# A change to a kernel

A Trainium2 kernel in raw Bass. Each change is traced through the code before it is run; then its result is given, and at the end why.

## The inputs

From the reference program:

~~~python
kernel_name = 'mk_gnn_resnorm_d2_gnn_r64_2f5480'
~~~

The reference program's inputs, by name, type and shape:

~~~text
x: float32 [50000, 128]
src: int32 [12500]
dst: int32 [12500]
edge_attr_128: float32 [12500, 128]
edge_type_8: int32 [12500]
L0_gnn_W_node: float32 [128, 128]
L0_gnn_b_node: float32 [128]
L0_gnn_W_edge: float32 [128, 128]
L0_gnn_b_edge: float32 [128]
L0_gnn_W_msg: float32 [128, 128]
L0_gnn_b_msg: float32 [128]
L1_gnn_W: float32 [2, 8, 128, 128]
L1_gnn_att_q: float32 [2, 128, 1]
L1_gnn_att_k: float32 [2, 128, 1]
L1_gnn_bias: float32 [2, 128]
~~~

## The kernel

This version passes the check below. Parts that the changes do not touch are left out, as marked.

~~~python
from contextlib import ExitStack
import concourse.bass as bass
from concourse import mybir
ALU = mybir.AluOpType
ACT = mybir.ActivationFunctionType
AX = mybir.AxisListType
F32 = mybir.dt.float32
BF16 = mybir.dt.bfloat16
I32 = mybir.dt.int32
U8 = mybir.dt.uint8
P = 128
EPS = 1e-5
SLOPE = 0.2
BIG = 1.0e30
SKIP = 1.0e6
G = 7
class Tally:
    def __init__(self, eng, sem):
        self.eng, self.sem, self.n = eng, sem, 0
    def of(self, ins):
        ins.then_inc(self.sem, 1)
        self.n += 1
        return ins
    def wait(self):
        self.eng.wait_ge(self.sem, self.n)
    def step(self, ins):
        self.of(ins)
        self.wait()
def graph_layers(nc, x, src, dst, ea, typ, w_node, b_node, w_edge, b_edge, w_msg, b_msg, w_rel, att_q,
                 att_k, bias, out):
    N, D = x.shape
    E = src.shape[0]
    R = w_rel.shape[1]
    TL = -(-E // P)
    TL += -TL % G
    NG = TL // G
    EP = P * TL
    FULL = E // TL
    REST = E - FULL * TL
    assert D == P and FULL == P - 1 and 0 < REST < TL and TL <= P
    BR = 6
    BC = N // P // BR
    BREM = N - BC * BR * P
    assert BREM <= P and (N // P) % BR == 0
    SLOTS = 4
    K_A = 1
    REST_STEPS = BC + 1 - K_A - 4 * NG
    HEAD = [REST_STEPS // 2, REST_STEPS - REST_STEPS // 2]
    K_H = [K_A + 2 * NG, K_A + 2 * NG + HEAD[0] + NG]
    K_M = [K_H[j] + HEAD[j] for j in range(2)]
    assert REST_STEPS >= 0 and NG % 2 == 0
    HOLD, HELD = NG // 2 - 1, NG // 2 + 2
    GD = G * D
    x1_table = nc.dram_tensor("x1_table", (EP, D), F32).ap()
    h1_table = nc.dram_tensor("h1_table", (EP, D), F32).ap()
    src_cols = nc.dram_tensor("src_cols", (TL, P), F32).ap()
    typ_cols = nc.dram_tensor("typ_cols", (TL, P), U8).ap()
    with ExitStack() as ctx:
        def sb(name, shape, dt=F32):
            return ctx.enter_context(nc.sbuf_tensor(name, shape, dt))
        def sem(name):
            return ctx.enter_context(nc.semaphore(name))
        xs = sb("xs", [P, TL, D])
        ysz = sb("ysz", [P, TL + 1, D])
        xd = sb("xd", [P, TL, D])
        work = sb("work", [P, 2, GD])
        stage = sb("stage", [P, SLOTS * BR * D])
        mats = sb("mats", [P, TL * R])
        hot = sb("hot", [P, TL, R], U8)
        tmpk = sb("tmpk", [P, G, R])
        opT = sb("opT", [P, 2, GD])
        typB = sb("typB", [P, TL, P], U8)
        wr = sb("wr", [P, R, D])
# ... lines 74 to 92 left out
        cols = {n: sb("c_" + n, [P, TL]) for n in
                ("same", "next", "pre", "suf", "rcp", "typ", "src1", "lg", "fm", "m", "t0")}
        colbf = sb("colbf", [P, 2, TL + 1], BF16)
        st = sb("st", [P, 2, 2 * BR, 6])
# ... lines 97 to 100 left out
        nm = sb("nm", [P, 2, 2 * BR])
        st7 = sb("st7", [P, G, 6])
        sm7 = sb("sm7", [P, G, 2])
        df7 = sb("df7", [P, G])
# ... lines 105 to 107 left out
        ps_y = ctx.enter_context(nc.psum_tensor("ps_y", [P, 2, 1024], F32))
        ps_t = ctx.enter_context(nc.psum_tensor("ps_t", [P, 1024], F32))
        ps_k = ctx.enter_context(nc.psum_tensor("ps_k", [P, 512], F32))
        ps_s = ctx.enter_context(nc.psum_tensor("ps_s", [P, 512], F32))
        ident = identS[:, 1:P + 1]
        ys = ysz[:, 1:TL + 1, :]
        same, nxt, pre, suf, rcp = (cols[n] for n in ("same", "next", "pre", "suf", "rcp"))
        typF, src1, lg, fm, mx, t0 = (cols[n] for n in ("typ", "src1", "lg", "fm", "m", "t0"))
        scr = xd[:, 0:16, :].rearrange("p a b -> p (a b)")
        prevI, nextI, typI, aboveI, diffI, lowI, dstF, srcF = (
            scr[:, j * P:j * P + TL].bitcast(I32) if j < 6 else scr[:, j * P:j * P + TL] for j in range(8))
        diags = scr[:, 8 * P:10 * P]
        spread = xd[:, 52:55, :].rearrange("p a b -> p (a b)")
# ... lines 121 to 130 left out
        srcB = work[:, 0, :]
        stepT = work[:, 1, 0:GD // 2].bitcast(BF16)
        hits = work[:, 1, GD // 2:GD // 2 + G * TL // 2].bitcast(BF16).rearrange("p (t c) -> p t c", c=TL)
        def slot(c):
            b = c % SLOTS
            return stage[:, b * BR * D:(b + 1) * BR * D].rearrange("p (r d) -> p r d", d=D)
        def grp(t, g):
            return t[:, bass.ds(g * G, G), :] if not isinstance(g, int) else t[:, g * G:g * G + G, :]
        def grpc(t, g):
            return t[:, bass.ds(g * G, G)] if not isinstance(g, int) else t[:, g * G:g * G + G]
        def row_of(t, c):
            return t[:, bass.ds(c, 1), :].rearrange("p a d -> p (a d)") if not isinstance(c, int) else t[:, c, :]
        def at(t, c):
            return t[:, bass.ds(c, 1)] if not isinstance(c, int) else t[:, c:c + 1]
        def wide(ap, n):
            return ap.unsqueeze(2).to_broadcast([ap.shape[0], ap.shape[1], n])
        def mid(ap, n):
            return ap.unsqueeze(1).to_broadcast([ap.shape[0], n, ap.shape[1]])
# ... lines 149 to 161 left out
        pro = sem("dve_steps")
        b_sum = sem("b_sum"); b_sd = sem("b_sd"); b_rs = sem("b_rs"); b_norm1 = sem("b_norm1"); b_norm2 = sem("b_norm2")
        a_T = sem("a_T"); a_Ts = sem("a_Ts"); a_msg = sem("a_msg"); a_ys = sem("a_ys")
        a_sum = sem("a_sum"); a_sd = sem("a_sd"); a_rs = sem("a_rs"); a_norm = sem("a_norm"); a_scan = sem("a_scan")
        p_step = sem("p_step"); p_row = sem("p_row"); p_ready = sem("p_ready")
# ... lines 167 to 183 left out
        def flat(v, a, n):
            return v[a:a + n]
        def load_cols(eng, dest, v, s):
            eng.dma_start(dest[0:FULL, :], v[0:FULL * TL].rearrange("(p t) -> p t", t=TL)).then_inc(s, 16)
            eng.dma_start(dest[FULL:P, 0:REST], v[FULL * TL:E].rearrange("(a t) -> a t", a=1)).then_inc(s, 16)
        N_IDX = 14
        N_PAR = 13
        block = ctx.enter_context(nc.Block())
        @block.sync
        def _(sp):
# ... lines 194 to 219 left out
            sp.dma_start(wr[:], w_rel[0].rearrange("r f g -> f r g")).then_inc(w0_in, 16)
            sp.dma_start(ys[0:FULL, :, :], ea[0:FULL * TL].rearrange("(p t) d -> p t d", t=TL)).then_inc(ea_in, 16)
            sp.dma_start(ys[FULL:P, 0:REST, :], ea[FULL * TL:E].unsqueeze(0)).then_inc(ea_in, 16)
            sp.dma_start(ys[FULL:P, REST:TL, :], ea[0:TL - REST].unsqueeze(0)).then_inc(ea_in, 16)
            sp.wait_ge(idx_Tsb, 2)
            sp.dma_start(src_cols, colsT[0:TL, 0:P]).then_inc(cols_out, 16)
# ... lines 226 to 230 left out
            def src_spread(g):
                part = src_flat[:, g * G * P:(g + 1) * G * P] if isinstance(g, int) else src_flat[:, bass.ds(g * (G * P), G * P)]
                sp.dma_start(srcB, part.to_broadcast([P, G * P])).then_inc(srcB_in, 16)
            src_spread(0)
            def bulk_step(k, kb):
                b = (kb - 1) % SLOTS
                sp.wait_ge(b_norm2, k)
                sp.dma_start(o_bulk[:, bass.ds((k - 1) * BR, BR), :] if not isinstance(k, int) else
                             o_bulk[:, (k - 1) * BR:k * BR, :], slot(b)).then_inc(bulk_out[b], 16)
                if isinstance(k, int) and k + SLOTS - 1 > BC:
                    return
                sp.wait_ge(bulk_out[b], (k - 1 - b) * (16 // SLOTS) + 16)
                if isinstance(k, int) and k + SLOTS - 1 == BC:
                    sp.dma_start(slot(b)[0:BREM, 0, :], x[BC * BR * P:N]).then_inc(bulk_in[b], 16)
                    return
                c = k + SLOTS - 1
                sp.dma_start(slot(b), x_bulk[:, bass.ds(c * BR, BR), :] if not isinstance(k, int) else
                             x_bulk[:, c * BR:(c + 1) * BR, :]).then_inc(bulk_in[b], 16)
            def bulk_steps(k0, n):
                turns = (n - SLOTS - 1) // SLOTS if k0 + n > BC - SLOTS else n // SLOTS
                with sp.Fori(0, turns) as i:
                    for q in range(SLOTS):
                        bulk_step(i * SLOTS + (k0 + q), (k0 + q) % SLOTS)
                for k in range(k0 + turns * SLOTS, k0 + n):
                    bulk_step(k, k % SLOTS)
# ... lines 256 to 267 left out
            for j in range(2):
# ... lines 269 to 272 left out
                with sp.Fori(0, NG // 2) as i:
                    for u in range(2):
                        sp.wait_ge(f_rows[j], i * 2 + (u + 1))
                        sp.dma_start(grp(rows, i * 2 + u), grp(buf, i * 2 + u)).then_inc(tab_out[j][u], 16)
                bulk_steps(K_H[j], HEAD[j] + NG)
            sp.wait_ge(b_norm2, BC + 1)
            sp.dma_start(out[BC * BR * P:N], slot(BC)[0:BREM, 0, :]).then_inc(bulk_out[BC % SLOTS], 16)
        @block.gpsimd
        def _(pool):
# ... lines 282 to 293 left out
            nc.gpsimd.affine_select(out=sel0, in_=sel0, compare_op=ALU.not_equal, fill=1.0, base=0,
                                    pattern=[[0, P]], channel_multiplier=1).then_inc(consts, 1)
            def gather(buf, table, idx, sems, bound, ready=None):
                for g in range(NG):
                    u = g % 2
                    if g >= 2:
                        pool.wait_ge(sems[u], 16 * G * (g // 2))
                    if ready:
                        pool.wait_ge(ready, g + 1)
                    for t in range(g * G, g * G + G):
                        extra = {} if bound is None else dict(bounds_check=bound, oob_is_err=False)
                        nc.gpsimd.indirect_dma_start(
                            out=buf[:, t, :], out_offset=None, in_=table,
                            in_offset=bass.IndirectOffsetOnAxis(ap=idx[:, t:t + 1], axis=0), **extra).then_inc(sems[u], 16)
            pool.wait_ge(idx_in, 16 * N_IDX)
            gather(xs, x, srcI, xs_in[0], None)
            pool.wait_ge(prol_d, 1)
            pool.wait_ge(cols_out, 32)
            pool.wait_ge(mix_s, 2)
            pool.wait_ge(wqk_p, 1)
            gather(xd, x, dstG, xd_in, None)
            for j in range(2):
                pool.wait_ge(p_ready, 1)
                if j == 1:
                    for g in range(NG):
                        pool.wait_ge(m_T[0], g + 1)
                        nc.gpsimd.tensor_copy(grp(xs, g), mid(relu_row[:, 0, :], G)).then_inc(refill, 1)
                for u in range(2):
                    pool.wait_ge(tab_out[j][u], 16 * NG // 2)
                gather(xs, tables[j][0], posI, xs_in[j + 1], EP - 1, ready=(a_norm, refill)[j])
            for b in range(SLOTS):
                pool.wait_ge(bulk_out[b], 16 * len(range(b, BC + 1, SLOTS)))
            for g in range(NG):
                pool.wait_ge(f_rows[2], g + 1)
                for t in range(g * G, g * G + G):
                    nc.gpsimd.indirect_dma_start(
                        out=out, out_offset=bass.IndirectOffsetOnAxis(ap=outI[:, t:t + 1], axis=0),
                        in_=xd[:, t, :], in_offset=None, bounds_check=N - 1, oob_is_err=False).then_inc(rows_out, 16)
            pool.wait_ge(rows_out, 16 * TL)
        @block.tensor
        def _(pe):
# ... lines 335 to 340 left out
            for a in range(2 * R):
                mm = pe.transpose(ps_y[:, a // R, a % R * P:(a % R + 1) * P], w_all[:, a, :], ident)
            mm.then_inc(wrT_p, 1)
            pe.wait_ge(diag_r, 1)
# ... lines 345 to 358 left out
            for g in range(NG):
                pe.wait_ge(p_step, g + 1)
                for t in range(G):
                    o = ps_y[:, 1, t * P:t * P + TL + 1]
                    pe.matmul(o, stepT[:, t * P:(t + 1) * P], colbf[:, 0, :], start=True, stop=False)
                    mm = pe.matmul(o, stepT[:, t * P:(t + 1) * P], colbf[:, 1, :], start=False, stop=True)
# ... lines 365 to 368 left out
                for t in range(G):
                    mm = pe.transpose(ps_t[:, t * P:(t + 1) * P], row_of(xs, g * G + t), ident)
                mm.then_inc(a_T, 1)
                pe.wait_ge(a_Ts, g * 2 + 2)
                for t in range(G):
                    mm = pe.transpose(ps_t[:, t * P:(t + 1) * P], row_of(ys, g * G + t), ident)
                mm.then_inc(a_T, 1)
                pe.wait_ge(a_Ts, g * 2 + 3)
                pe.wait_ge(a_ys, g + 1)
                for t in range(G):
                    o = ps_y[:, 0, t * P:(t + 1) * P]
                    pe.matmul(o, opT[:, 0, t * P:(t + 1) * P], m_node, start=True, stop=False)
                    pe.matmul(o, opT[:, 1, t * P:(t + 1) * P], m_edge, start=False, stop=False)
                    mm = pe.matmul(o, sel0, c_row, start=False, stop=True)
                mm.then_inc(a_msg, 1)
            uses = [0]
            def carry_product(mat, rhs, n):
                uses[0] += 1
                pe.wait_ge(cy_in, uses[0])
                pe.matmul(ps_s[:, 0:n], mat, rhs, start=True, stop=True).then_inc(cy_ps, 1)
            def carry_turn():
                uses[0] += 1
                pe.wait_ge(cy_in, uses[0])
                pe.transpose(ps_s[:, 0:P], turn[:, 0:P], ident).then_inc(cy_ps, 1)
            def node_scores(j):
                buf = (xd, ys)[j]
                for g in range(NG):
                    u = g % 2
                    pe.wait_ge(f_rows[j], g + 1)
                    pe.wait_ge(f_Ts[j], g + 1)
                    for t in range(G):
                        mm = pe.transpose(ps_t[:, t * P:(t + 1) * P], row_of(buf, g * G + t), ident)
                    mm.then_inc(f_T[j], 1)
                    pe.wait_ge(f_Ts[j], g + 2)
# ... lines 403 to 407 left out
            def relation_products(j):
                pe.wait_ge(w_diff, j + 1)
                def turn_rows(g, u, rows_in):
                    pe.wait_ge(xs_in[j + 1][u], rows_in)
                    pe.wait_ge(m_Ts[j], g + 1)
                    for t in range(G):
                        mm = pe.transpose(ps_t[:, t * P:(t + 1) * P], row_of(xs, g * G + t), ident)
                    mm.then_inc(m_T[j], 1)
                def key_scores(g, u):
                    pe.wait_ge(m_Ts[j], g + 2)
                    pe.wait_ge(m_ks[j], g + 1)
                    for t in range(G):
                        mm = pe.matmul(ps_k[:, t * R:(t + 1) * R], opT[:, u, t * P:(t + 1) * P],
                                       wqk[:, j, :, 1], start=True, stop=True)
                    mm.then_inc(m_k[j], 1)
                def products(g, u):
                    pe.wait_ge(m_ys[j], g + 1)
                    for r in range(R):
# ... lines 426 to 428 left out
                        for t in range(G):
                            rows = (work[:, n % 2, :] if r else opT[:, u, :])[:, t * P:(t + 1) * P]
                            mm = pe.matmul(ps_y[:, u, t * P:(t + 1) * P], rows, wr[:, r, :],
                                           start=(r == 0 and t % 4 == 0), stop=(r == R - 1),
                                           skip_group_check=True)
# ... lines 434 to 447 left out
            carry_product(carryF[:], t0[:, TL - 1:TL], 1)
            carry_product(carryF[:], ys[:, TL - 1, :], P)
            node_scores(0)
            for j in range(2):
# ... lines 452 to 454 left out
                carry_product(carryB[:], mx[:, 0:1], 1)
                carry_product(carryF[:], fm[:, TL - 1:TL], 1)
                carry_product(carryB[:], rcp[:, 0:1], 1)
                carry_product(carryF[:], ys[:, TL - 1, :], P)
                if j == 0:
                    node_scores(1)
        @block.scalar
        def _(act):
            a = nc.scalar
            def copy(o, i_):
                return a.activation(o, i_, ACT.Copy)
            act.sem_inc(a_Ts, 1)
            act.sem_inc(a_ys, 1)
            for j in range(2):
                act.sem_inc(f_qs[j], 1)
# ... lines 470 to 475 left out
            act.wait_ge(wmT_p, 1)
            copy(w_mT, ps_t[:, 0:P]).then_inc(wmT_s, 1)
            act.wait_ge(wrT_p, 1)
            copy(wT[:, 0:R, :], ps_y[:, 0, :].rearrange("p (a b) -> p a b", b=P))
            copy(wT[:, R:2 * R, :], ps_y[:, 1, :].rearrange("p (a b) -> p a b", b=P)).then_inc(wrT_s, 1)
            act.wait_ge(mix_p, 1)
            copy(m_node, ps_t[:, P:2 * P]).then_inc(mix_s, 1)
            copy(m_edge, ps_t[:, 2 * P:3 * P]).then_inc(mix_s, 1)
            act.wait_ge(wqk_p, 1)
            copy(wqk[:].rearrange("p l r a -> p (l r a)"), ps_k[:, 0:4 * R]).then_inc(wqk_s, 1)
            def bulk_sd(k, kb, first=True, second=True):
                h, lo, hi = kb % 2, 0 if first else BR, 2 * BR if second else BR
                act.wait_ge(b_sum, k + 1)
                a.activation(sd[:, h, lo:hi], df[:, h, lo:hi], ACT.Sqrt, bias=epsc[:, 0:1], scale=1.0 / D).then_inc(b_sd, 1)
            def bulk_norms(k, kb, first=True, second=True):
                h = kb % 2
                act.wait_ge(b_rs, k + 1)
                for half, c, s_ in ((0, kb, b_norm1), (1, kb - 1, b_norm2)):
                    if not (first, second)[half]:
                        continue
                    for r in range(BR):
                        n = half * BR + r
                        ins = a.activation(slot(c)[:, r, :], slot(c)[:, r, :], ACT.Identity,
                                           bias=nm[:, h, n:n + 1], scale=rs[:, h, n:n + 1])
                    ins.then_inc(s_, 1)
            def bulk_step(k, kb, first=True, second=True):
                bulk_sd(k, kb, first, second)
                bulk_norms(k, kb, first, second)
            def out_of_psum(o, i_, producer, n, done):
                act.wait_ge(producer, n)
                copy(o, i_).then_inc(done, 1)
            bulk_step(0, 0, second=False)
            for k in range(1, K_A):
                bulk_step(k, k % SLOTS)
            for i in range(NG // 2):
                for u in range(2):
                    g = i * 2 + u
                    kA, kB = (i * SLOTS + (K_A + 2 * u + q) for q in range(2))
                    bA, bB = ((K_A + 2 * u + q) % SLOTS for q in range(2))
                    out_of_psum(opT[:, 0, :], ps_t[:, 0:GD], a_T, g * 2 + 1, a_Ts)
                    bulk_sd(kA, bA)
                    out_of_psum(opT[:, 1, :], ps_t[:, 0:GD], a_T, g * 2 + 2, a_Ts)
                    act.wait_ge(a_sum, g + 1)
                    a.activation(sd7[:], df7[:], ACT.Sqrt, bias=epsc[:, 0:1], scale=1.0 / D).then_inc(a_sd, 1)
                    bulk_norms(kA, bA)
                    out_of_psum(grp(ys, g).rearrange("p a b -> p (a b)"), ps_y[:, 0, 0:GD], a_msg, g + 1, a_ys)
                    act.wait_ge(a_rs, g + 1)
                    for t in range(G):
                        ins = a.activation(row_of(xs, g * G + t), row_of(xs, g * G + t), ACT.Identity,
                                           bias=nm7[:, u, t:t + 1], scale=rs7[:, u, t:t + 1])
                    ins.then_inc(a_norm, 1)
                    bulk_sd(kB, bB)
                    bulk_norms(kB, bB)
            def query_rows_out(j, g, u):
                out_of_psum(opT[:, u, :], ps_t[:, 0:GD], f_T[j], g + 1, f_Ts[j])
            def query_scores_out(j, g):
                out_of_psum(grp(q8, g), ps_k[:, 0:G * R].rearrange("p (t r) -> p t r", r=R), f_q[j], g + 1, f_qs[j])
            def norm_rows(j, g, u, last=None):
                act.wait_ge(f_sum[j], g + 1)
                a.activation(sd7[:], df7[:], ACT.Sqrt, bias=epsc[:, 0:1], scale=1.0 / D).then_inc(f_sd[j], 1)
                if last is not None:
                    query_rows_out(j, last, 1 - u)
                act.wait_ge(f_rs[j], g + 1)
                for t in range(G):
                    ins = a.activation(row_of(xd, g * G + t), row_of(xd, g * G + t), ACT.Identity,
                                       bias=nm7[:, u, t:t + 1], scale=rs7[:, u, t:t + 1])
                ins.then_inc(f_rows[j], 1)
                if last is not None:
                    query_scores_out(j, last)
            norm_rows(0, 0, 0)
            norm_rows(0, 1, 1, last=0)
            for i in range(1, NG // 2):
                for u in range(2):
                    norm_rows(0, i * 2 + u, u, last=i * 2 + (u - 1))
            query_rows_out(0, NG - 1, 1)
            query_scores_out(0, NG - 1)
            for j in range(2):
                def rows_T(g, u):
                    act.wait_ge(m_mask[j], (g + 1) * (R - 1))
                    out_of_psum(opT[:, u, :], ps_t[:, 0:GD], m_T[j], g + 1, m_Ts[j])
                def products_out(g, u):
                    out_of_psum(grp(ys, g).rearrange("p a b -> p (a b)"), ps_y[:, u, 0:GD],
                                m_used[j], (g + 1) * (R - 1) + 2, m_ys[j])
                def group(g, q, k):
                    rows_T(g + 1, (q + 1) % 2)
                    bulk_step(k, (K_M[j] + q) % SLOTS)
                    products_out(g, q % 2)
                for k in range(K_H[j], K_M[j]):
                    bulk_step(k, k % SLOTS)
                rows_T(0, 0)
                for i in range(NG // SLOTS):
                    for q in range(SLOTS):
                        group(i * SLOTS + q, q, i * SLOTS + (K_M[j] + q))
                for g in range(NG // SLOTS * SLOTS, NG - 1):
                    group(g, g % SLOTS, K_M[j] + g)
                bulk_step(K_M[j] + NG - 1, (K_M[j] + NG - 1) % SLOTS)
                products_out(NG - 1, 1)
                if j == 1:
                    bulk_step(BC + 1, (BC + 1) % SLOTS, first=False)
                act.wait_ge(s_arg[j], 1)
                a.activation(lg[:], lg[:], ACT.Exp).then_inc(s_exp[j], 1)
                act.wait_ge(s_alpha[j], 1)
                act.wait_ge(m_ys[j], NG + 2)
                for g in range(NG):
                    for t in range(G):
                        ins = a.activation(row_of(ys, g * G + t), row_of(ys, g * G + t), ACT.Copy, scale=at(lg, g * G + t))
                    ins.then_inc(n_y[j], 1)
                if j == 0:
                    def relu_rows(g, u, last=None):
                        act.wait_ge(f_sum[1], g + 1)
                        a.activation(grp(ys, g), grp(ys, g), ACT.Relu).then_inc(f_rows[1], 1)
                        if last is not None:
                            query_rows_out(1, last, 1 - u)
                            query_scores_out(1, last)
                    relu_rows(0, 0)
                    relu_rows(1, 1, last=0)
                    for i in range(1, NG // 2):
                        for u in range(2):
                            relu_rows(i * 2 + u, u, last=i * 2 + (u - 1))
                    query_rows_out(1, NG - 1, 1)
                    query_scores_out(1, NG - 1)
                else:
                    for i in range(NG // 2):
                        for u in range(2):
                            norm_rows(2, i * 2 + u, u)
        @block.vector
        def _(dve):
            v = nc.vector
            T = Tally(dve, pro)
            STT, TT, TS = v.scalar_tensor_tensor, v.tensor_tensor, v.tensor_scalar
            for j in range(2):
                dve.sem_inc(m_mask[j], 2 * (R - 1))
                dve.sem_inc(m_ks[j], 1)
            dve.wait_ge(idx_in, 16 * N_IDX)
            T.of(v.tensor_copy(srcF, srcI[:]))
            T.of(v.tensor_copy(typF[:], typI))
            T.of(v.tensor_copy(dstF, dstI[:]))
            T.of(v.tensor_copy(first[:], dstI[:, 0:1]))
            T.of(TT(same[:], dstI[:], prevI, ALU.is_equal))
            T.of(TT(nxt[:], dstI[:], nextI, ALU.is_equal))
            T.of(TS(dstG[:], dstI[:], float(N - 1), None, ALU.min))
            T.step(TT(diffI, dstI[:], aboveI, ALU.subtract))
            T.step(TS(src1[:], srcF, 1.0, None, ALU.add))
            dve.sem_inc(idx_f, 1)
            T.of(v.tensor_tensor_scan(pre[:], same[:], same[:], 1.0, ALU.mult, ALU.min))
            T.of(v.tensor_tensor_scan(suf[:, ::-1], nxt[:, ::-1], nxt[:, ::-1], 1.0, ALU.mult, ALU.min))
            T.of(STT(t0[:], nxt[:], SKIP, dstF, ALU.mult, ALU.add))
            T.of(TS(lowI, diffI, 255, None, ALU.bitwise_and))
            T.step(v.memset(colbf[:, 0, TL:TL + 1], 1.0))
            T.of(v.memset(colbf[:, 1, TL:TL + 1], 0.0))
            T.of(v.tensor_copy(outI[:], t0[:]))
            T.of(TT(colbf[:, 0, 0:TL], diffI, lowI, ALU.subtract))
            T.of(v.tensor_copy(colbf[:, 1, 0:TL], lowI))
            dve.wait_ge(consts, 7)
            T.of(TS(diags[:, 0:P], ident, pre[:, TL - 1:TL], None, ALU.mult))
            T.step(TS(diags[:, P:2 * P], ident, suf[:, 0:1], None, ALU.mult))
            dve.sem_inc(diag_r, 1)
            dve.wait_ge(par_in, 16 * N_PAR)
            T.step(TT(bcol[:, 2:3], bcol[:, 0:1], bcol[:, 1:2], ALU.add))
            T.of(TS(relu_row[:], bias_row[:], 0.0, None, ALU.max))
            T.step(TS(b_rep, ones[:], bcol[:, 2:3], None, ALU.mult))
            dve.sem_inc(brep_r, 1)
            dve.wait_ge(diag_p, 1)
# ... lines 639 to 645 left out
            dve.wait_ge(mix_s, 2)
            T.step(TT(c_row, ps_t[:, 3 * P:4 * P], bm_row, ALU.add))
            dve.sem_inc(c_r, 1)
            dve.sem_inc(prol_d, 1)
            def sums(stats, s2, d):
                T.of(TT(s2, stats[:, :, 1:3], stats[:, :, 4:6], ALU.add))
                T.step(TT(d, stats[:, :, 1], stats[:, :, 4], ALU.subtract))
                T.step(STT(d, d, 32.0, d, ALU.mult, ALU.mult))
                return TT(d, d, s2[:, :, 1], ALU.add)
            def scales(dev, s2, r_, n_):
                T.step(v.reciprocal(r_, dev))
                return STT(n_, s2[:, :, 0], -0.5, r_, ALU.mult, ALU.mult)
            def bulk_first(k, kb, rows=range(BR)):
                dve.wait_ge(bulk_in[kb], (k - kb) * (16 // SLOTS) + 16)
                for r in rows:
                    T.of(v.bn_stats(st[:, kb % 2, r, :], slot(kb)[:, r, :]))
            def bulk_shift(k, kb):
                dve.wait_ge(b_norm1, k)
                T.of(TT(slot(kb - 1), slot(kb - 1), mid(relu_row[:, 1, :], BR), ALU.add))
            def bulk_second(k, kb, rows=range(BR)):
                for r in rows:
                    if r == 0:
                        T.wait()
                    T.of(v.bn_stats(st[:, kb % 2, BR + r, :], slot(kb - 1)[:, r, :]))
            def bulk_sums(k, kb, lo=0, hi=2 * BR):
                h = kb % 2
                T.wait()
                sums(st[:, h, lo:hi, :], sm[:, h, lo:hi, :], df[:, h, lo:hi]).then_inc(b_sum, 1)
            def bulk_scales(k, kb, lo=0, hi=2 * BR):
                h = kb % 2
                dve.wait_ge(b_sd, k + 1)
                scales(sd[:, h, lo:hi], sm[:, h, lo:hi, :], rs[:, h, lo:hi], nm[:, h, lo:hi]).then_inc(b_rs, 1)
            def bulk_statistics(k, kb, first=True, second=True):
                if first:
                    bulk_first(k, kb)
                if second:
                    bulk_shift(k, kb)
                    bulk_second(k, kb)
                bulk_sums(k, kb, 0 if first else BR, 2 * BR if second else BR)
            def bulk_step(k, kb, first=True, second=True):
                bulk_statistics(k, kb, first, second)
                bulk_scales(k, kb, 0 if first else BR, 2 * BR if second else BR)
            def bulk_piece(n, k, kb):
                if n < 2:
                    bulk_first(k, kb, range(n * BR // 2, (n + 1) * BR // 2))
                elif n == 2:
                    bulk_shift(k, kb)
                elif n < 5:
                    bulk_second(k, kb, range((n - 3) * BR // 2, (n - 2) * BR // 2))
                elif n == 5:
                    bulk_sums(k, kb)
                elif n == 7:
                    bulk_scales(k, kb)
            def scan_rows(g):
                for t in range(G):
                    c = g * G + t
                    T.step(STT(row_of(ys, c), row_of(ysz, c), at(same, c), row_of(ys, c), ALU.mult, ALU.add))
            def stats7(buf, g):
                for t in range(G):
                    T.of(v.bn_stats(st7[:, t, :], row_of(buf, g * G + t)))
                T.wait()
            T.step(v.memset(ysz[:, 0, :], 0.0))
            bulk_step(0, 0, second=False)
            for k in range(1, K_A):
                bulk_step(k, k % SLOTS)
            def search(g):
                dve.wait_ge(p_row, g + 1)
                rows = ps_y[:, 1, :].rearrange("p (t c) -> p t c", c=P)[:, 0:G, :]
                mine = wide(grpc(src1, g), TL)
                T.of(TS(grpc(mx, g), rows[:, :, TL], float(TL), None, ALU.mult))
                T.step(TT(hits, rows[:, :, 0:TL], mine, ALU.is_le))
                T.step(v.tensor_reduce(grpc(fm, g), hits, AX.X, ALU.add))
                T.step(TT(hits, rows[:, :, 0:TL], mine, ALU.is_equal))
                T.step(v.tensor_reduce(grpc(lg, g), hits, AX.X, ALU.max))
            for r in range(R):
                T.of(TS(hot[:, :, r], typF[:], float(r), None, ALU.is_equal))
            for i in range(NG // 2):
                for u in range(2):
                    g = i * 2 + u
                    dve.wait_ge(srcB_in, i * 32 + (16 * u + 16))
                    TS(stepT, srcB, first[:, 0:1], None, ALU.is_ge).then_inc(p_step, 1)
                    kA, kB = (i * SLOTS + (K_A + 2 * u + q) for q in range(2))
                    bA, bB = ((K_A + 2 * u + q) % SLOTS for q in range(2))
                    bulk_statistics(kA, bA)
                    dve.wait_ge(xs_in[0][u], i * (16 * G) + 16 * G)
                    stats7(xs, g)
                    sums(st7[:], sm7[:], df7[:]).then_inc(a_sum, 1)
                    bulk_scales(kA, bA)
                    search(g)
                    dve.wait_ge(a_sd, g + 1)
                    scales(sd7[:], sm7[:], rs7[:, u, :], nm7[:, u, :]).then_inc(a_rs, 1)
                    bulk_statistics(kB, bB)
                    dve.wait_ge(a_ys, g + 2)
                    scan_rows(g)
                    bulk_scales(kB, bB)
            T.step(TT(fm[:], fm[:], mx[:], ALU.add))
            T.step(TS(lg[:], lg[:], -SKIP, SKIP - TL - 1.0, ALU.mult, ALU.add))
            T.step(TT(lg[:], lg[:], fm[:], ALU.add))
            T.step(v.tensor_copy(posI[:], lg[:]))
            dve.sem_inc(p_ready, 1)
            uses = [0]
            def hand_over():
                uses[0] += 1
                dve.sem_inc(cy_in, 1)
            def take():
                dve.wait_ge(cy_ps, uses[0])
            def carried():
                hand_over()
                take()
            def carried_rows():
                carried()
                T.step(v.tensor_copy(carry, ps_s[:, 0:P]))
            T.step(v.tensor_tensor_scan(t0[:], same[:], ones[:, 0:TL], 0.0, ALU.mult, ALU.add))
            carried()
            T.step(STT(t0[:], pre[:], ps_s[:, 0:1], t0[:], ALU.mult, ALU.add))
            T.step(v.reciprocal(rcp[:], t0[:]))
            carried_rows()
            def whole_sums(g):
                for t in range(G):
                    c = g * G + t
                    T.of(STT(row_of(ys, c), carry, at(pre, c), row_of(ys, c), ALU.mult, ALU.add))
                T.wait()
            for i in range(NG // 2):
                for u in range(2):
                    g = i * 2 + u
                    whole_sums(g)
                    dve.wait_ge(xd_in[u], i * (16 * G) + 16 * G)
                    for t in range(G):
                        c = g * G + t
                        T.of(STT(row_of(xd, c), row_of(ys, c), at(rcp, c), row_of(xd, c), ALU.mult, ALU.add))
                    T.wait()
                    stats7(xd, g)
                    sums(st7[:], sm7[:], df7[:]).then_inc(f_sum[0], 1)
                    dve.wait_ge(f_sd[0], g + 1)
                    scales(sd7[:], sm7[:], rs7[:, u, :], nm7[:, u, :]).then_inc(f_rs[0], 1)
            for j in range(2):
                for k in range(K_H[j], K_M[j]):
                    bulk_step(k, k % SLOTS)
                dve.wait_ge((w0_in, w1_in)[j], 16)
                T.step(TT(wr[:, 1:R, :], wr[:, 1:R, :], mid(wr[:, 0, :], R - 1), ALU.subtract))
                dve.sem_inc(w_diff, 1)
                if j == 0:
                    dve.wait_ge(typB_in, 16)
                def hold_queries():
                    dve.wait_ge(f_qs[j], NG + 1)
                    T.step(TS(t0[:], nxt[:], -1.0, 1.0, ALU.mult, ALU.add))
                    T.step(TT(q8, q8, wide(t0[:], R), ALU.mult))
                    for r in range(R):
                        T.of(v.tensor_tensor_scan(q8[:, ::-1, r], nxt[:, ::-1], q8[:, ::-1, r], 0.0, ALU.mult, ALU.add))
                    T.wait()
                    hand_over()
                def held_queries():
                    take()
                    for r in range(R):
                        T.of(STT(q8[:, :, r], suf[:], ps_s[:, r:r + 1], q8[:, :, r], ALU.mult, ALU.add))
                def group(g, q, k):
                    dve.wait_ge(m_Ts[j], g + 2)
                    bulk_piece(0, k, k % SLOTS)
                    for r in range(1, R):
                        n = g * (R - 1) + r - 1
                        dve.wait_ge(m_used[j], n + 1)
                        STT(work[:, n % 2, :], grp(typB, g).rearrange("p a b -> p (a b)"), float(r),
                            opT[:, q % 2, :], ALU.is_equal, ALU.mult).then_inc(m_mask[j], 1)
                        bulk_piece(r, k, k % SLOTS)
                    dve.wait_ge(m_k[j], g + 1)
                    TT(tmpk[:], ps_k[:, 0:G * R].rearrange("p (t r) -> p t r", r=R), grp(hot, g), ALU.mult).then_inc(m_ks[j], 1)
                    dve.wait_ge(m_ks[j], g + 2)
                    T.step(v.tensor_reduce(grpc(lg, g), tmpk[:], AX.X, ALU.add))
                    if g == HOLD:
                        hold_queries()
# ... lines 816 to 822 left out
                if j == 1:
                    bulk_step(BC + 1, (BC + 1) % SLOTS, first=False)
                T.step(TT(q8, q8, hot[:], ALU.mult))
                T.step(v.tensor_reduce(t0[:], q8, AX.X, ALU.add))
                T.step(TT(t0[:], t0[:], lg[:], ALU.add))
                T.step(STT(lg[:], t0[:], SLOPE, t0[:], ALU.mult, ALU.max))
                T.step(TS(t0[:], same[:], 1.0, BIG, ALU.subtract, ALU.mult))
                T.step(v.tensor_tensor_scan(fm[:], t0[:], lg[:], -BIG, ALU.add, ALU.max))
                T.step(v.tensor_copy(turn[:, 0:1], fm[:, TL - 1:TL]))
                carried()
                T.of(v.tensor_tensor_scan(turn[0:1, 1:P + 1], far[0:1, :], ps_s[0:1, 0:P], -BIG, ALU.add, ALU.max))
                T.step(v.memset(turn[0:1, 0:1], -BIG))
                carried()
                T.step(v.tensor_copy(mx[:, 0:1], ps_s[:, 0:1]))
                T.step(v.tensor_tensor_scan(fm[:], t0[:], lg[:], mx[:, 0:1], ALU.add, ALU.max))
                T.step(TT(t0[:], nxt[:], fm[:], ALU.mult))
                T.step(TT(t0[:], fm[:], t0[:], ALU.subtract))
                T.step(v.tensor_tensor_scan(mx[:, ::-1], nxt[:, ::-1], t0[:, ::-1], 0.0, ALU.mult, ALU.add))
                carried()
                T.step(STT(mx[:], suf[:], ps_s[:, 0:1], mx[:], ALU.mult, ALU.add))
                T.step(TT(lg[:], lg[:], mx[:], ALU.subtract))
                dve.sem_inc(s_arg[j], 1)
                dve.wait_ge(s_exp[j], 1)
                T.step(v.tensor_tensor_scan(fm[:], same[:], lg[:], 0.0, ALU.mult, ALU.add))
                carried()
                T.step(STT(fm[:], pre[:], ps_s[:, 0:1], fm[:], ALU.mult, ALU.add))
                T.step(TT(t0[:], nxt[:], fm[:], ALU.mult))
                T.step(TT(t0[:], fm[:], t0[:], ALU.subtract))
                T.step(v.tensor_tensor_scan(rcp[:, ::-1], nxt[:, ::-1], t0[:, ::-1], 0.0, ALU.mult, ALU.add))
                carried()
                T.step(STT(rcp[:], suf[:], ps_s[:, 0:1], rcp[:], ALU.mult, ALU.add))
                T.step(TS(rcp[:], rcp[:], 1e-16, None, ALU.add))
                T.step(v.reciprocal(rcp[:], rcp[:]))
                T.step(TT(lg[:], lg[:], rcp[:], ALU.mult))
                dve.sem_inc(s_alpha[j], 1)
                for g in range(NG):
                    dve.wait_ge(n_y[j], g + 1)
                    scan_rows(g)
                carried_rows()
                for i in range(NG // 2):
                    for u in range(2):
                        g = i * 2 + u
                        whole_sums(g)
                        ins = TT(grp(ys, g), grp(ys, g), mid(bias_row[:, j, :], G), ALU.add)
                        if j == 0:
                            ins.then_inc(f_sum[1], 1)
                            continue
                        T.step(ins)
                        T.step(STT(grp(xd, g), grp(ys, g), 0.0, grp(xd, g), ALU.max, ALU.add))
                        stats7(xd, g)
                        sums(st7[:], sm7[:], df7[:]).then_inc(f_sum[2], 1)
                        dve.wait_ge(f_sd[2], g + 1)
                        scales(sd7[:], sm7[:], rs7[:, u, :], nm7[:, u, :]).then_inc(f_rs[2], 1)
_INS = ['x', 'src', 'dst', 'edge_attr_128', 'edge_type_8', 'L0_gnn_W_node', 'L0_gnn_b_node', 'L0_gnn_W_edge',
        'L0_gnn_b_edge', 'L0_gnn_W_msg', 'L0_gnn_b_msg', 'L1_gnn_W', 'L1_gnn_att_q', 'L1_gnn_att_k', 'L1_gnn_bias']
def kernel(**inputs):
# ... lines 879 to 883 left out
    for name in _INS:
        a = np.ascontiguousarray(inputs[name])
        arrays[f"in_{name}"] = a
        args.append(nc.dram_tensor(f"in_{name}", a.shape, mybir.dt.from_np(a.dtype), kind="ExternalInput").ap())
    args.append(nc.dram_tensor("out_0", inputs["x"].shape, F32, kind="ExternalOutput").ap())
# ... lines 889 to 892 left out
~~~

## The check

Each version is built for the chip and then run in the instruction-level simulator with its race detector on. The run must end, and the outputs must be finite and agree with the reference within bounds. A version can fail by a data race, a semaphore race, a deadlock, NaN or inf, wrong values, a read of memory that it has not written, or a refusal by the build. The simulator fills memory that was never written with NaN and refuses most reads of bytes that still belong to an earlier tile. The race detector takes semaphore waits and drains, with what follows from them, as order. Queue order serves between TensorE's matmuls and transposes, except in the row-tile case below; on another engine it does not order a compute instruction's write after an earlier compute instruction's read, whatever the distance. It also counts as data races, when nothing orders them, two engines on one PSUM bank and 32-partition quadrant, reads included; two matmuls from different row tiles of one tiling mode into one bank and quadrant; and two Pool instructions in which different Q7 cores both read or both write the same 16 partitions, the cores being counted from each operand's start partition. A wait on an engine's compute instruction covers its earlier compute instructions. Most reads of SBUF or PSUM bytes last written under another tensor's name are refused, padding included.

## Change 1, to the kernel above

~~~diff
--- before.py
+++ after.py
@@ -21,8 +21,8 @@
         ins.then_inc(self.sem, 1)
         self.n += 1
         return ins
-    def wait(self):
-        self.eng.wait_ge(self.sem, self.n)
+    def wait(self, n=None):
+        self.eng.wait_ge(self.sem, self.n if n is None else n)
     def step(self, ins):
         self.of(ins)
         self.wait()
@@ -515,10 +515,10 @@
                     out_of_psum(opT[:, 0, :], ps_t[:, 0:GD], a_T, g * 2 + 1, a_Ts)
                     bulk_sd(kA, bA)
                     out_of_psum(opT[:, 1, :], ps_t[:, 0:GD], a_T, g * 2 + 2, a_Ts)
+                    bulk_norms(kA, bA)
+                    out_of_psum(grp(ys, g).rearrange("p a b -> p (a b)"), ps_y[:, 0, 0:GD], a_msg, g + 1, a_ys)
                     act.wait_ge(a_sum, g + 1)
                     a.activation(sd7[:], df7[:], ACT.Sqrt, bias=epsc[:, 0:1], scale=1.0 / D).then_inc(a_sd, 1)
-                    bulk_norms(kA, bA)
-                    out_of_psum(grp(ys, g).rearrange("p a b -> p (a b)"), ps_y[:, 0, 0:GD], a_msg, g + 1, a_ys)
                     act.wait_ge(a_rs, g + 1)
                     for t in range(G):
                         ins = a.activation(row_of(xs, g * G + t), row_of(xs, g * G + t), ACT.Identity,
@@ -540,14 +540,12 @@
                     ins = a.activation(row_of(xd, g * G + t), row_of(xd, g * G + t), ACT.Identity,
                                        bias=nm7[:, u, t:t + 1], scale=rs7[:, u, t:t + 1])
                 ins.then_inc(f_rows[j], 1)
-                if last is not None:
-                    query_scores_out(j, last)
-            norm_rows(0, 0, 0)
-            norm_rows(0, 1, 1, last=0)
-            for i in range(1, NG // 2):
-                for u in range(2):
-                    norm_rows(0, i * 2 + u, u, last=i * 2 + (u - 1))
+                if last:
+                    query_scores_out(j, last - 1)
+            for g in range(NG):
+                norm_rows(0, g, g % 2, last=g - 1 if g else None)
             query_rows_out(0, NG - 1, 1)
+            query_scores_out(0, NG - 2)
             query_scores_out(0, NG - 1)
             for j in range(2):
                 def rows_T(g, u):
@@ -581,18 +579,16 @@
                         ins = a.activation(row_of(ys, g * G + t), row_of(ys, g * G + t), ACT.Copy, scale=at(lg, g * G + t))
                     ins.then_inc(n_y[j], 1)
                 if j == 0:
-                    def relu_rows(g, u, last=None):
+                    for g in range(NG):
                         act.wait_ge(f_sum[1], g + 1)
                         a.activation(grp(ys, g), grp(ys, g), ACT.Relu).then_inc(f_rows[1], 1)
-                        if last is not None:
-                            query_rows_out(1, last, 1 - u)
-                            query_scores_out(1, last)
-                    relu_rows(0, 0)
-                    relu_rows(1, 1, last=0)
-                    for i in range(1, NG // 2):
-                        for u in range(2):
-                            relu_rows(i * 2 + u, u, last=i * 2 + (u - 1))
-                    query_rows_out(1, NG - 1, 1)
+                        if g % 2:
+                            query_rows_out(1, g // 2, g // 2 % 2)
+                            if g > 1:
+                                query_scores_out(1, g // 2 - 1)
+                    for g in range(NG // 2, NG):
+                        query_rows_out(1, g, g % 2)
+                        query_scores_out(1, g - 1)
                     query_scores_out(1, NG - 1)
                 else:
                     for i in range(NG // 2):
@@ -696,27 +692,37 @@
                     bulk_sums(k, kb)
                 elif n == 7:
                     bulk_scales(k, kb)
-            def scan_rows(g):
+            def scan_rows(g, between=lambda t: None):
                 for t in range(G):
                     c = g * G + t
-                    T.step(STT(row_of(ys, c), row_of(ysz, c), at(same, c), row_of(ys, c), ALU.mult, ALU.add))
+                    T.of(STT(row_of(ys, c), row_of(ysz, c), at(same, c), row_of(ys, c), ALU.mult, ALU.add))
+                    at_ = T.n
+                    between(t)
+                    T.wait(at_)
+            def row_stats(buf, g, ts=range(G)):
+                for t in ts:
+                    T.of(v.bn_stats(st7[:, t, :], row_of(buf, g * G + t)))
             def stats7(buf, g):
-                for t in range(G):
-                    T.of(v.bn_stats(st7[:, t, :], row_of(buf, g * G + t)))
+                row_stats(buf, g)
                 T.wait()
             T.step(v.memset(ysz[:, 0, :], 0.0))
             bulk_step(0, 0, second=False)
             for k in range(1, K_A):
                 bulk_step(k, k % SLOTS)
-            def search(g):
+            def search(g, between):
                 dve.wait_ge(p_row, g + 1)
                 rows = ps_y[:, 1, :].rearrange("p (t c) -> p t c", c=P)[:, 0:G, :]
                 mine = wide(grpc(src1, g), TL)
                 T.of(TS(grpc(mx, g), rows[:, :, TL], float(TL), None, ALU.mult))
-                T.step(TT(hits, rows[:, :, 0:TL], mine, ALU.is_le))
-                T.step(v.tensor_reduce(grpc(fm, g), hits, AX.X, ALU.add))
-                T.step(TT(hits, rows[:, :, 0:TL], mine, ALU.is_equal))
-                T.step(v.tensor_reduce(grpc(lg, g), hits, AX.X, ALU.max))
+                for n, (op, o, red) in enumerate(((ALU.is_le, fm, ALU.add), (ALU.is_equal, lg, ALU.max))):
+                    T.of(TT(hits, rows[:, :, 0:TL], mine, op))
+                    at_ = T.n
+                    between(2 * n)
+                    T.wait(at_)
+                    T.of(v.tensor_reduce(grpc(o, g), hits, AX.X, red))
+                    at_ = T.n
+                    between(2 * n + 1)
+                    T.wait(at_)
             for r in range(R):
                 T.of(TS(hot[:, :, r], typF[:], float(r), None, ALU.is_equal))
             for i in range(NG // 2):
@@ -728,15 +734,17 @@
                     bA, bB = ((K_A + 2 * u + q) % SLOTS for q in range(2))
                     bulk_statistics(kA, bA)
                     dve.wait_ge(xs_in[0][u], i * (16 * G) + 16 * G)
-                    stats7(xs, g)
+                    row_stats(xs, g, range(3))
+                    bulk_scales(kA, bA)
+                    search(g, lambda n: row_stats(xs, g, range(3 + n, 4 + n)))
                     sums(st7[:], sm7[:], df7[:]).then_inc(a_sum, 1)
-                    bulk_scales(kA, bA)
-                    search(g)
+                    dve.wait_ge(a_ys, g + 2)
+                    scan_rows(g, lambda t: bulk_first(kB, bB, range(t, t + 1)) if t < BR else None)
                     dve.wait_ge(a_sd, g + 1)
                     scales(sd7[:], sm7[:], rs7[:, u, :], nm7[:, u, :]).then_inc(a_rs, 1)
-                    bulk_statistics(kB, bB)
-                    dve.wait_ge(a_ys, g + 2)
-                    scan_rows(g)
+                    bulk_shift(kB, bB)
+                    bulk_second(kB, bB)
+                    bulk_sums(kB, bB)
                     bulk_scales(kB, bB)
             T.step(TT(fm[:], fm[:], mx[:], ALU.add))
             T.step(TS(lg[:], lg[:], -SKIP, SKIP - TL - 1.0, ALU.mult, ALU.add))
~~~

### Trace

1. The diff, hunk by hunk.
- `Tally.wait` takes an optional count `n`; the semaphore is still `pro`.
- ScalarE first loop: `bulk_norms(kA, bA)` and the `ps_y[:, 0]` to `ys` copy move ahead of the `a_sum` wait and the `sd7` square root.
- `norm_rows(0, ...)`: `query_scores_out` lags one more group (`ps_k`, `q8`, `f_q`, `f_qs`).
- ReLU part of layer 0: the `query_rows_out(1, ...)` and `query_scores_out(1, ...)` calls are spaced out (`ps_t`, `opT`, `ps_k`).
- VectorE helpers: `scan_rows` and `search` take a `between` callback and wait for a saved count; `row_stats` is split out of `stats7`.
- VectorE first loop: statistics of `xs` spread into `search`, chunk kB's `bulk_first` into `scan_rows`, `scales` moved after the scan.

2. `Tally.wait`: `self.n if n is None else n`. Old callers pass nothing and get the old count. A saved count is at least 1, and `pro` only rises, one per `T.of`. The wait means "instruction number n and all before it are complete", and nothing later.

3. ScalarE first loop: can it stall? For g = 0, the copy of `ys` waits `a_msg` >= 1. TensorE gives that after `a_Ts` >= 3 (1 pre-increment plus the two `opT` copies) and `a_ys` >= 1 (pre-increment). Both copies precede it in the ScalarE stream. `bulk_norms(kA, bA)` waits `b_rs`, given by VectorE's `bulk_scales(kA, bA)`, which now sits before `search` and needs only `b_sd` from `bulk_sd(kA, bA)`, issued earlier. VectorE's `a_ys` >= 2 is met by a copy that no longer stands behind `a_sum`; `a_sum` is itself raised before that wait. `a_sd` is waited on after `a_sum`. No cycle appears for g = 0, nor for later groups, where every count moves by one per group. A few TensorE waits in this loop are left out.

4. PSUM in that loop: ScalarE reads `ps_y[:, 0, 0:GD]`, 896 fp32, banks 0 and 1 of that tensor. VectorE's `search` reads `ps_y[:, 1]`, the other two banks. They may overlap in time without sharing a bank.

5. `norm_rows` with `if last:`. For g = 0, `last` is None; for g = 1, `last` is 0 and no scores are drained; for g = 2, `query_scores_out(0, 0)`; at g = NG-1, scores of NG-3. The two trailing calls drain NG-2 and NG-1. Each group is drained once, in order. Does the lag block TensorE? `query_rows_out(0, g-1)` needs `f_T` >= g, so TensorE must have got past the score product of g-2. If that product waits for `ps_k` to be drained of g-3, that drain was issued at the end of `norm_rows(g-1)`. The score lines of `node_scores` are left out, but the printed counts allow progress.

6. ReLU part: odd g calls `query_rows_out(1, g // 2, g // 2 % 2)`. g = 1 gives rows 0; g = 3 gives rows 1 and scores 0; g = NG-1 gives rows NG/2-1 and scores NG/2-2. The tail loop does rows g and scores g-1 from NG/2 on, then scores NG-1. Every group occurs once in order, and `f_rows[1]` runs ahead, which only helps TensorE.

7. `scan_rows` with `between`: row c reads `row_of(ysz, c)`, the row written by the previous step. `at_ = T.n` is taken after the scan's `T.of`, so `T.wait(at_)` covers exactly that scan before the next one. Calls t = 0..5 add one `bn_stats` of chunk kB each into `st[:, kB % 2, t, :]`. Their reader is `bulk_sums`, which begins with `T.wait()` on the full count. This chain closes.

8. `search` with `between`: the compare into `hits` is waited on before the reduce reads it, and the first reduce is waited on before `hits` is overwritten. These edges close too. The callbacks write statistics: rows 0, 1, 2 before `bulk_scales`; row 3 at `between(0)`, 4 at `between(1)`, 5 at `between(2)`, 6 at `between(3)`. All seven rows of `st7` are written.

9. Is row 6 complete before `sums` reads it? Take the last pass, n = 1, and say the second reduce gets count c. `T.of(v.tensor_reduce(grpc(o, g), hits, AX.X, red))` makes `T.n` = c; `at_` = c; `between(3)` issues `v.bn_stats(st7[:, 6, :], ...)` as c+1; `T.wait(at_)` waits `pro` >= c. `search` then returns. Rows 3, 4 and 5 are below c and covered; row 6 is not.

10. The next VectorE instruction is the head of `sums(st7[:], sm7[:], df7[:])`: `T.of(TT(s2, stats[:, :, 1:3], stats[:, :, 4:6], ALU.add))`. It reads `st7[:, 6, 1:3]` and `st7[:, 6, 4:6]`. `sums` has no wait before it; the old `stats7(xs, g)` ended in `T.wait()`, and that wait is gone here because `row_stats` has none. Could another semaphore stand between? No printed line lies between `search(g, ...)` and `sums(...)`. The Trainium skill's VectorE page says the per-op drain does not make a same-engine read after write safe, and measured stale reads with no semaphore between consecutive ops. So the write of row 6 and this read are unordered in every group, starting at g = 0. The first `T.step` inside `sums` comes after this read.

11. Remaining buffers: `sm7` is rewritten by the next group's `sums` after `T.wait` calls that follow the last `scales`; `df7` is rewritten only after `a_sd` of the group before; `nm7[:, u]` and `rs7[:, u]` are rewritten after `a_sd`, whose producer follows the earlier normalisations on ScalarE. These stay ordered.

12. Weighing: no cycle, no bad count, no unwritten input was found. The one fault is in step 10, present on every schedule at the first group: `bn_stats` of row 6 into `st7` and the adjacent add that reads it have no wait between them. The detector is expected to report it as a data race before the values are compared.

Verdict before the run: it fails with a data race (chance of passing: 4 in 100).

### Result

The version failed with a data race.

~~~text
RaceCondition: Single-core race (core 0)
READ(st7) without proper synchronization with prior op WRITE(st7) which is DVE instruction #83, but this READ is only synchronized with DVE instructions through #82.
Prior Instruction I-7935 : DVE BNStats out=[dt.float32@st7_set+36:[[42, 128], [1, 6]]] in=[dt.float32@xs_set+768:[[12544, 128], [1, 128]]]  update:S[dve_steps]++1
Current Instruction I-7937 : DVE TensorTensor wait:S[dve_steps]>=77 out=[dt.float32@sm7_set:[[14, 128], [1, 14]]] in=[dt.float32@st7_set+1:[[42, 128], [6, 7], [1, 2]], dt.float32@st7_set+4:[[42, 128], [6, 7], [1, 2]]] op=AluOpType.add  update:S[dve_steps]++1
~~~

## Trying a fix

Step 10 found this fault. `st7_set+36` is row 6, read from `xs_set+768`: DVE instruction #83. The `TensorTensor` into `sm7` waits only for `dve_steps` >= 77, the saved count of the last reduce, hence coverage through #82. The reader needs a full-count wait or an explicit drain before it.

~~~diff
--- before.py
+++ after.py
@@ -738,4 +738,5 @@
                     bulk_scales(kA, bA)
                     search(g, lambda n: row_stats(xs, g, range(3 + n, 4 + n)))
+                    T.wait()
                     sums(st7[:], sm7[:], df7[:]).then_inc(a_sum, 1)
                     dve.wait_ge(a_ys, g + 2)
~~~

`T.wait()` uses the count after the row 6 `bn_stats`, so all seven rows of `st7` are complete before `sums` reads them. The instruction is already issued and depends on no later one, so no cycle arises and no count moves. The statistics read in `scan_rows` already meet `T.wait()` in `bulk_sums`. The remaining risk is a second fault in the ScalarE reordering or the lagged score drains, some of whose TensorE partners are left out. Chance of passing: 91 in 100.

The patched version passed the check.

The run confirms that the full-count `T.wait()` before `sums` closes the race and that the simulator finds nothing else to report; the patched version was not run on a chip. The patch cures the fault. It gives up only the overlap of row 6's `bn_stats` with the head of `sums`, and the spread statistics stay. A full wait in place of the last `T.wait(at_)` in `search` would also do.

## Why change 1 failed

The rule that decides the case comes from the check, the message and the Trainium skill's VectorE page: a later VectorE instruction may read what an earlier one wrote only when a wait that covers the writer, or an explicit drain, stands between them. The pipeline flush after each op does not supply that order, and stale reads between consecutive ops were measured on trn2. Before the change, the `T.wait()` that ended `stats7(xs, g)` protected the read. A chip could therefore take stale statistics for that row; this kernel on a chip is not run.

The trace in hindsight. The forecast was right, with the cause named. Steps 9 and 10 decided it, and they hold.

One side remark of step 3 is false: not every count moves by one per group, since `a_Ts` rises by two, as do `b_sd` and `b_rs` for the two chunks kA and kB. Its finding of no cycle stands. Step 5's progress claim touched the left-out lines of `node_scores`, and step 3 noted unseen TensorE waits; the patched version, which keeps those reorderings, settles both for the simulator. Its pass also agrees with steps 7, 8 and 11, since the added wait was the only change. No second fault appeared.

To carry over. When a wait is narrowed to a saved count so that other instructions can be slipped in behind it, check that the last one slipped in is still covered by a wait or an explicit drain before its reader, above all when the old helper ended in a full wait.
